# A change to a kernel

A Trainium2 kernel in raw Bass. Each change is traced through the code before it is run; then its result is given, and at the end why.

## The inputs

From the reference program:

~~~python
kernel_name = 'mk_metaformer_d1_conv_nchw1024_d4a4d3'
~~~

The reference program's inputs, by name, type and shape:

~~~text
x: float32 [1, 1024, 64, 64]
L0_conv_log_A: float32 [64]
L0_conv_dt_w: float32 [1, 64]
L0_conv_dt_b: float32 [1]
L0_conv_ln_w: float32 [64, 64]
L0_conv_ln_b: float32 [64, 64]
L0_ffn_in_proj_w: float32 [4096, 1024]
L0_ffn_conv1d_w: float32 [2048, 1, 4]
L0_ffn_conv1d_bias: float32 [2048]
L0_ffn_x_proj_w: float32 [96, 2048]
L0_ffn_dt_proj_w: float32 [2048, 64]
L0_ffn_dt_proj_bias: float32 [2048]
L0_ffn_A_log: float32 [2048, 16]
L0_ffn_D: float32 [2048]
L0_ffn_conv1d_b_w: float32 [2048, 1, 4]
L0_ffn_conv1d_b_bias: float32 [2048]
L0_ffn_x_proj_b_w: float32 [96, 2048]
L0_ffn_dt_proj_b_w: float32 [2048, 64]
L0_ffn_dt_proj_b_bias: float32 [2048]
L0_ffn_A_b_log: float32 [2048, 16]
L0_ffn_D_b: float32 [2048]
L0_ffn_out_proj_w: float32 [1024, 2048]
~~~

## The kernel

This version passes the check below. Parts that the changes do not touch are left out, as marked.

~~~python
from contextlib import ExitStack
import concourse.bass as bass
from concourse import mybir
F32 = mybir.dt.float32
ALU = mybir.AluOpType
ACT = mybir.ActivationFunctionType
P = 128
C = 1024
HW = 4096
ROW = 64
NT = HW // P
KT = C // P
DI = 2048
DB = DI // P
NS = 16
R = 64
XO = R + 2 * NS
T = 512
NCH = HW // T
TB = T // P
TAPS = 4
HALO = TAPS - 1
G = 4
NG = NS // G
NOUT = 6
PN = [2, 5, 8, 11]
VN = [n for n in range(NS) if n not in PN]
NV, NP = len(VN), len(PN)
NW = 4
EPS_C, EPS_HW, EPS_T = 1e-6, 1e-5, 1e-5
FMAX = 3.4028234663852886e38
LOAD = 16
NPAR = NS + 4
BIAS, BIAS_HIGH, BIAS_LOW, ONE = range(NS, NPAR)
def ds(start, n):
    return bass.ds(start, n)
def hold(eng, sem, value, passed):
    eng.wait_ge(sem, value)
    eng.sem_inc(passed, 1)
class Scope:
    def __init__(self, nc, stage):
        self.nc, self.stage, self.stack, self.sems = nc, stage, ExitStack(), []
    def __enter__(self):
        self.stack.__enter__()
        return self
    def __exit__(self, *a):
        self.stack.__exit__(*a)
        if self.sems:
            self.nc.clear_and_free_semaphores(self.sems)
            self.nc.all_engine_barrier()
    def sb(self, name, shape):
        return self.stack.enter_context(self.nc.sbuf_tensor(f"{self.stage}_{name}", shape, F32))
    def ps(self, name, shape):
        return self.stack.enter_context(self.nc.psum_tensor(f"{self.stage}_{name}", shape, F32))
    def sem(self, name):
        self.sems.append(self.nc.alloc_semaphore(f"{self.stage}_{name}"))
        return self.sems[-1]
    def block(self):
        return self.stack.enter_context(self.nc.Block())
def stage_channel_norm(nc, passed, xn, ident, mean_w, mean_ps, x_d):
    NX = 3
    FULL, LEFT = NT // NX, NT % NX
    with Scope(nc, "n1") as sc:
# ... lines 64 to 76 left out
        @block.gpsimd
        def _(pool):
            nc.gpsimd.memset(ident[:], 0.0).then_inc(const_ready, 1)
            pool.wait_ge(const_ready, 1)
            nc.gpsimd.affine_select(out=ident[:], in_=ident[:], compare_op=ALU.not_equal, fill=1.0, base=0,
                                    pattern=[[-1, P]], channel_multiplier=1).then_inc(const_ready, 1)
            nc.gpsimd.memset(mean_w[:], 1.0 / HW).then_inc(const_ready, 1)
            nc.gpsimd.memset(zero[:], 0.0).then_inc(const_ready, 1)
        @block.sync
        def _(sp):
            for i in range(NX):
                sp.dma_start(xin[:, i], x_v[:, :, i * P:(i + 1) * P]).then_inc(x_loaded[i], LOAD)
            def reload(j, i):
                sp.wait_ge(transposed, j * NX + i + 1)
                sp.dma_start(xin[:, i], x_v[:, :, ds(j * (NX * P) + (NX + i) * P, P)]).then_inc(x_loaded[i], LOAD)
            with sp.Fori(0, FULL - 1) as j:
                for i in range(NX):
                    reload(j, i)
            for i in range(LEFT):
                reload(FULL - 1, i)
# ... lines 97 to 101 left out
            def transpose(j, i):
                pe.wait_ge(x_loaded[i], (j + 1) * LOAD)
                pe.wait_ge(normalised, j * NX + i + 1)
                for k in range(KT):
                    last = nc.tensor.matmul(xt[:, i, k * P:(k + 1) * P], xin[:, i, k], ident[:], is_transpose=True,
                                            start=(k % 4 == 0), stop=(k % 4 == 3))
                last.then_inc(transposed, 1)
            def add_to_mean(j, i):
                pe.wait_ge(normalised, j * NX + i + NX + 1)
                for h in range(2):
                    nc.tensor.matmul(mean_ps[:, h * 512:(h + 1) * 512], mean_w[:],
                                     xn[:, ds(j * (NX * C) + i * C + h * 512, 512)], start=False, stop=False)
# ... lines 114 to 124 left out
        def _(dve):
            def statistics(j, i):
                dve.wait_ge(transposed, j * NX + i + 1)
                for h in range(2):
                    last = nc.vector.bn_stats(stats[:, i, h], xt[:, i, h * 512:(h + 1) * 512])
                last.then_inc(chain, 1)
                hold(dve, chain, j * (2 * NX) + i * 2 + 1, passed)
                nc.vector.bn_aggr(mv[:, i], stats[:, i].rearrange("p a b -> p (a b)")).then_inc(chain, 1)
                dve.wait_ge(chain, j * (2 * NX) + i * 2 + 2)
                nc.vector.tensor_scalar(mv[:, i, 1:2], mv[:, i, 1:2], EPS_C, None, ALU.add).then_inc(var_ready, 1)
            def normalise(j, i):
                dve.wait_ge(std_ready, j * NX + i + 1)
                nc.vector.reciprocal(rstd[:, i:i + 1], std[:, i:i + 1]).then_inc(inverted, 1)
                dve.wait_ge(inverted, j * NX + i + 1)
                nc.vector.tensor_scalar(xn[:, ds(j * (NX * C) + i * C, C)], xt[:, i], mv[:, i, 0:1],
                                        rstd[:, i:i + 1], ALU.subtract, ALU.mult).then_inc(normalised, 1)
            dve.sem_inc(normalised, NX)
            statistics(0, 0)
# ... lines 143 to 151 left out
        def _(act):
            def root(j, i):
                act.wait_ge(var_ready, j * NX + i + 1)
                nc.scalar.activation(std[:, i:i + 1], mv[:, i, 1:2], ACT.Sqrt).then_inc(std_ready, 1)
            with act.Fori(0, FULL) as j:
                for i in range(NX):
                    root(j, i)
            for i in range(LEFT):
                root(FULL, i)
def stage_pixel_variance(nc, xn, mean_w, mean_ps, rstd2):
    with Scope(nc, "n2") as sc:
# ... lines 163 to 168 left out
        @block.gpsimd
        def _(pool):
            nc.gpsimd.memset(zero[:], 0.0).then_inc(zero_ready, 1)
        @block.vector
        def _(dve):
            with dve.Fori(0, NT) as t:
                nc.vector.tensor_tensor(xn[:, ds(t * C, C)], xn[:, ds(t * C, C)], mean_ps[:],
                                        ALU.subtract).then_inc(centred, 1)
            dve.wait_ge(var_done, 1)
            nc.vector.tensor_scalar(rstd2[:], var_ps[:], EPS_HW, None, ALU.add).then_inc(chain, 1)
            dve.wait_ge(chain, 2)
            nc.vector.reciprocal(rstd2[:], rstd2[:]).then_inc(chain, 1)
        @block.scalar
        def _(act):
            with act.Fori(0, NT // 2) as j:
                for s in range(2):
                    act.wait_ge(zero_ready, 1)
                    act.wait_ge(summed, j * 2 + s + 1)
                    act.wait_ge(centred, j * 2 + s + 1)
                    nc.scalar.activation(sq[:, s], xn[:, ds(j * (2 * C) + s * C, C)], ACT.Square).then_inc(squared, 1)
            act.wait_ge(chain, 1)
            nc.scalar.activation(rstd2[:], rstd2[:], ACT.Sqrt).then_inc(chain, 1)
# ... lines 191 to 206 left out
def stage_channel_scan(nc, passed, xn, ident, rstd2, mv, x_d, lnw_d, lnb_d, dtw_d, dtb_d, loga_d):
    with Scope(nc, "n3") as sc:
# ... lines 209 to 218 left out
        par_loaded, x_loaded = sc.sem("par_loaded"), [sc.sem("x_loaded0"), sc.sem("x_loaded1")]
        scaled, normed, dt_done = sc.sem("scaled"), sc.sem("normed"), sc.sem("dt_done")
        ab_done, log_done, relu_done = sc.sem("ab_done"), sc.sem("log_done"), sc.sem("relu_done")
        sp_done, decay_done, scan_done = sc.sem("sp_done"), sc.sem("decay_done"), sc.sem("scan_done")
# ... lines 223 to 227 left out
        def _(sp):
            for dst, src in ((lnw, lnw_d), (lnb, lnb_d), (aneg, loga_d), (dtw, dtw_d), (dtb, dtb_d)):
                sp.dma_start(dst[:], src).then_inc(par_loaded, LOAD)
            for s in range(2):
                sp.dma_start(xin[:, s], x_v[:, :, s * P:(s + 1) * P]).then_inc(x_loaded[s], LOAD)
            with sp.Fori(0, NT // 2 - 1) as j:
                for s in range(2):
                    sp.wait_ge(transposed, j * 2 + s + 1)
                    sp.dma_start(xin[:, s], x_v[:, :, ds(j * (2 * P) + (2 + s) * P, P)]).then_inc(x_loaded[s], LOAD)
        @block.gpsimd
        def _(pool):
            with pool.Fori(0, NT) as t:
                nc.gpsimd.tensor_tensor(xn[:, ds(t * C, C)], xn[:, ds(t * C, C)], rstd2[:],
                                        ALU.mult).then_inc(scaled, 1)
        @block.vector
        def _(dve):
            nc.vector.memset(row_w[:], 0.0).then_inc(setup, 1)
            dve.wait_ge(setup, 1)
            for r in range(2):
                nc.vector.memset(row_w[r * ROW:(r + 1) * ROW, r * ROW:(r + 1) * ROW], 1.0).then_inc(setup, 1)
            dve.wait_ge(par_loaded, 5 * LOAD)
            dve.wait_ge(setup, 3)
            nc.vector.tensor_scalar(row_w[:], row_w[:], dtw[:], None, ALU.mult).then_inc(setup, 1)
            dve.sem_inc(added, 2)
            def affine(j):
                for s in range(2):
                    dve.wait_ge(scaled, j * 2 + s + 1)
                    nc.vector.tensor_scalar(xn[:, ds(j * (2 * C) + s * C, C)], xn[:, ds(j * (2 * C) + s * C, C)],
                                            lnw[:, ds(j * 2 + s, 1)], lnb[:, ds(j * 2 + s, 1)],
                                            ALU.mult, ALU.add).then_inc(normed, 1)
            def relu(j):
                for s in range(2):
                    dve.wait_ge(dt_done, j * 2 + s + 1)
                    dve.wait_ge(decay_done, j * 2 + s + 1)
                    nc.vector.tensor_scalar(sp_[:, s], dt_ps[:, s], dtb[:], 0.0, ALU.add,
                                            ALU.max).then_inc(relu_done, 1)
            def add_log(j):
                for s in range(2):
                    dve.wait_ge(log_done, j * 2 + s + 1)
                    dve.wait_ge(relu_done, j * 2 + s + 1)
                    nc.vector.tensor_tensor(sp_[:, s], sp_[:, s], mag[:, s], ALU.add).then_inc(sp_done, 1)
            def scan(j):
                for s in range(2):
                    dve.wait_ge(decay_done, j * 2 + s + 3)
                    dve.wait_ge(added, j * 2 + s + 1)
                    nc.vector.tensor_tensor_scan(scanned[:, s], decay[:, s], xn[:, ds(j * (2 * C) + s * C, C)], 0.0,
                                                 ALU.mult, ALU.add).then_inc(scan_done, 1)
                for s in range(2):
                    dve.wait_ge(scan_done, j * 2 + s + 3)
                    dve.wait_ge(transposed, j * 2 + s + 1)
                    nc.vector.tensor_tensor(xn[:, ds(j * (2 * C) + s * C, C)], scanned[:, s], xt[:, s],
                                            ALU.add).then_inc(added, 1)
                for s in range(2):
                    hold(dve, added, j * 2 + s + 3, passed)
                    for h in range(2):
                        last = nc.vector.bn_stats(stats[:, s, h], xn[:, ds(j * (2 * C) + s * C + h * 512, 512)])
                    last.then_inc(chain, 1)
                for s in range(2):
                    hold(dve, chain, j * 6 + s + 1, passed)
                    nc.vector.bn_aggr(mv_t[:, s], stats[:, s].rearrange("p a b -> p (a b)")).then_inc(chain, 1)
                for s in range(2):
                    dve.wait_ge(chain, j * 6 + s + 3)
                    nc.vector.tensor_copy(mv[:, ds(j * 4 + s * 2, 2)], mv_t[:, s]).then_inc(chain, 1)
            def step(j, before=True, after=True):
                if after:
                    affine(j + 1)
                relu(j)
                if before:
                    scan(j - 1)
                add_log(j)
# ... lines 298 to 304 left out
        def _(act):
            act.wait_ge(par_loaded, 5 * LOAD)
            nc.scalar.activation(aneg[:], aneg[:], ACT.Exp).then_inc(achain, 1)
            act.wait_ge(achain, 1)
            nc.scalar.mul(aneg[:], aneg[:], -1.0).then_inc(achain, 1)
# ... lines 310 to 312 left out
            with act.Fori(0, NT // 2) as j:
# ... lines 314 to 316 left out
                for s in range(2):
                    act.wait_ge(ab_done, j * 4 + s + 1)
                    nc.scalar.activation(mag[:, s], mag[:, s], ACT.Exp, scale=-1.0).then_inc(ab_done, 1)
                for s in range(2):
                    act.wait_ge(ab_done, j * 4 + s + 3)
                    nc.scalar.activation(mag[:, s], mag[:, s], ACT.Ln, bias=1.0).then_inc(log_done, 1)
                for s in range(2):
                    act.wait_ge(par_loaded, 5 * LOAD)
                    act.wait_ge(sp_done, j * 2 + s + 1)
                    act.wait_ge(scan_done, j * 2 + s + 1)
                    nc.scalar.activation(decay[:, s], sp_[:, s], ACT.Exp,
                                         scale=aneg[:, ds(j * 2 + s, 1)]).then_inc(decay_done, 1)
        @block.tensor
        def _(pe):
            def dt_rows(j, ahead):
                for s in range(2):
                    pe.wait_ge(normed, j * 2 + s + 1)
                    if ahead:
                        pe.wait_ge(ab_done, j * 4 - 4 + s + 1)
                    for h in range(2):
                        last = nc.tensor.matmul(dt_ps[:, s, h * 512:(h + 1) * 512], row_w[:],
                                                xn[:, ds(j * (2 * C) + s * C + h * 512, 512)], start=True, stop=True)
                    last.then_inc(dt_done, 1)
            def transpose(j):
                for s in range(2):
                    pe.wait_ge(x_loaded[s], (j + 1) * LOAD)
                    pe.wait_ge(added, j * 2 + s + 1)
                    for k in range(KT):
                        last = nc.tensor.matmul(xt[:, s, k * P:(k + 1) * P], xin[:, s, k], ident[:], is_transpose=True,
                                                start=(k % 4 == 0), stop=(k % 4 == 3))
                    last.then_inc(transposed, 1)
# ... lines 348 to 353 left out
def stage_token_norm(nc, xn, ident, mv, hnT_d, x1T_d, x_pad_d):
    with Scope(nc, "n4") as sc:
# ... lines 356 to 370 left out
        @block.gpsimd
        def _(pool):
            nc.gpsimd.memset(zero[:], 0.0).then_inc(zero_ready, 1)
            with pool.Fori(0, NT // 2) as j:
                for s in range(2):
                    pool.wait_ge(x_t, j * 2 + s + 1)
                    nc.gpsimd.tensor_copy(xs[:, s], xn[:, ds(j * (2 * C) + s * C, C)]).then_inc(x_moved, 1)
        @block.vector
        def _(dve):
            dve.sem_inc(x_copied, 2)
            nc.vector.tensor_scalar(rstd[:], mv3[:, :, 1], EPS_T, None, ALU.add).then_inc(chain, 1)
            dve.wait_ge(chain, 2)
            nc.vector.reciprocal(rstd[:], rstd[:]).then_inc(chain, 1)
            dve.wait_ge(chain, 3)
            nc.vector.scalar_tensor_tensor(nmr[:], mv3[:, :, 0], -1.0, rstd[:], ALU.mult,
                                           ALU.mult).then_inc(stats_ready, 1)
            with dve.Fori(0, NT // 2) as j:
                for s in range(2):
# ... lines 389 to 446 left out
def stage_scan(nc, rev, ident, hnT_d, win_d, wx_d, wdt_d, convp_d, par_d, skip_d,
# ... lines 448 to 450 left out
    with Scope(nc, name) as sc:
# ... lines 452 to 459 left out
        zero = sc.sb("zero", [P, T])
        proj = sc.sb("proj", [XO, T])
        bcast_b, bcast_c = sc.sb("bcast_b", [P, NS, T]), sc.sb("bcast_c", [P, NS, T])
        par, skip = sc.sb("par", [P, DB, 1 + NS]), sc.sb("skip", [P, 2, 1])
        prm, unit_prm = sc.sb("prm", [P, DB * NPAR]), sc.sb("unit_prm", [P, 2, NPAR])
        wdt = sc.sb("wdt", [R, 2, P])
        xc = sc.sb("xc", [P, 2, T])
        state = sc.sb("state", [P, DB * NS])
        v, dt = sc.sb("v", [P, T]), sc.sb("dt", [P, T])
        mag = sc.sb("mag", [P, T])
        delta, u, du, ud = (sc.sb(n, [P, 2, T]) for n in ("delta", "u", "du", "ud"))
        w = sc.sb("w", [P, NW, G, T])
        hc = sc.sb("hc", [P, NOUT, T])
        hs, hp = sc.sb("hs", [P, NP, T]), sc.sb("hp", [P, NP, T])
        y_out = sc.sb("y_out", [P, 2, TB, P])
        da = sc.ps("da", [P, 2, T])
        h = sc.ps("h", [P, 2, T])
        yT = sc.ps("yT", [P, TB, P])
        proj_ps = sc.ps("proj_ps", [P, T])
        dt_ps, in_ps = sc.ps("dt_ps", [P, T]), sc.ps("in_ps", [P, T])
        names = ("setup", "hn_loaded", "diag_done", "in_mm", "in_copied", "conv_mm", "xc_copied", "proj_mm",
                 "proj_closed", "proj_copied", "bc_stored", "dt_mm", "dt_read", "v_done", "mag_done", "ln_done", "delta_done",
                 "par_loaded", "prm_step", "unit_prm_done", "u_done", "du_done", "ud_done", "exp_done", "w_done", "scan_done", "hc_done", "h_saved",
                 "hc_used", "hp_done", "hp_used", "yT_copied", "stored", "passed")
        S = {n: sc.sem(n) for n in names}
        b_loaded, c_loaded = [sc.sem(f"b_loaded{g}") for g in range(NG)], [sc.sem(f"c_loaded{g}") for g in range(NG)]
        a_in, p_in, b_in, win_in = ([sc.sem(f"{n}{s}") for s in range(2)] for n in ("a_in", "p_in", "b_in", "win_in"))
        NA = 3
        NPL = 2
        NB = 1
        SCR = 4 * NW - 3
        def t0(k):
            return (NCH - 1) * T - k * T if rev else k * T
        def col(k):
            return t0(k) + HALO
        def flip(ap):
            return ap[:, ::-1] if rev else ap
        last_col = 0 if rev else T - 1
        def h_slot(n):
            if n in PN:
                return hs[:, PN.index(n)]
            return h[:, VN.index(n) % 2]
        def state_at(j, s, end, n):
            if end and s == 1:
                return state[:, n:n + 1]
            return state[:, ds(j * (2 * NS) + (s + 1) * NS + n, 1)]
        def state_before(j, s, n):
            return state[:, ds(j * (2 * NS) + s * NS + n, 1)]
        x_at = 0 if rev else HALO
        tap_at = [HALO - k if rev else k for k in range(TAPS)]
        def chunks(eng, pair, between, prologue):
            prologue()
            with eng.Fori(0, DB // 2) as j:
                pair(eng, j, j, a=True, b=False)
            between()
            with eng.Fori(0, NCH - 1) as k:
                with eng.Fori(0, DB // 2 - 1) as j:
                    pair(eng, k * (DB // 2) + j, j, a=True, b=True, k=k)
                pair(eng, k * (DB // 2) + DB // 2 - 1, DB // 2 - 1, a=True, b=True, k=k, end=True)
            with eng.Fori(0, DB // 2 - 1) as j:
                pair(eng, (NCH - 1) * (DB // 2) + j, j, a=False, b=True, k=NCH - 1)
            pair(eng, NCH * (DB // 2) - 1, DB // 2 - 1, a=False, b=True, k=NCH - 1, end=True)
        def a_pair(m, b):
            return m + DB // 2 if b else m
        LATE = 3
        IN_AT, IN2_AT, CONV, PROJ, SKIP = (0, 2), (8, 11), 5, 11, 11
        POOL_AT = [5, 8, 11, 14]
# ... lines 527 to 532 left out
        def _(sp):
            def load_win(s, db):
                sp.dma_start(win[:, s], win_d[ds(db, 1)].rearrange("o p k d -> (o p) k d")).then_inc(win_in[s], LOAD)
            def load_hn(k):
                sp.dma_start(hn[:], hnT_d.rearrange("(k p) t -> p k t", p=P)[:, :, ds(t0(k), T)]
                             ).then_inc(S["hn_loaded"], LOAD)
            def load_a(s, db, k, with_win=True):
                if first and with_win:
                    load_win(s, db)
                if first:
                    halo = x[:, s, T:T + HALO]
                    sp.dma_start(halo, x_pad_d[ds(db * P, P), ds(col(k) + T, HALO)]).then_inc(a_in[s], LOAD)
                else:
                    sp.dma_start(x[:, s], x_pad_d[ds(db * P, P), ds(t0(k), T + HALO)]).then_inc(a_in[s], LOAD)
                sp.dma_start(wx[:, s], wx_d[ds(db, 1)].rearrange("o p k -> (o p) k")).then_inc(a_in[s], LOAD)
                sp.dma_start(convp[:, s], convp_d[ds(db, 1)].rearrange("o p k -> (o p) k")).then_inc(a_in[s], LOAD)
            def load_p(s, u_, db):
                sp.dma_start(wdt[:, s], wdt_d[ds(db, 1)].rearrange("o p k -> (o p) k")).then_inc(p_in[s], LOAD)
                sp.dma_start(xc[:, s], xc_d[ds(u_, 1)].rearrange("o p k -> (o p) k")).then_inc(p_in[s], LOAD)
            def load_b(s, u_, db):
                sp.dma_start(skip[:, s], skip_d[ds(db, 1)].rearrange("o p k -> (o p) k")).then_inc(b_in[s], LOAD)
                if not first:
                    load_win(s, db)
# ... lines 556 to 571 left out
            def pair(eng, m, j, a, b, k=None, end=False, more=True):
                n = stores[a, b]
                ma = a_pair(m, b)
                ka = 0 if not b else k + 1
                start = base[a, b] + (m * (2 * n) if b and a or not b else (m - (NCH - 1) * (DB // 2)) * (2 * n))
                for s in range(2):
                    if not b and first and not end:
                        hold(sp, S["in_mm"], ma * 2 + s + 1, S["passed"])
                        load_win(s, j * 2 + s + 2)
                for s in range(2):
                    db = j * 2 + s
                    ua, ub = ma * 2 + s, m * 2 + s
                    db2 = s if end else db + 2
                    nxt2 = b and (a or not end)
                    if nxt2:
                        hold(sp, S["du_done"], ub + 1, S["passed"])
                        load_p(s, ub + 2, db2)
                    if b:
                        hold(sp, S["yT_copied"], ub + 1, S["passed"])
                        sp.dma_start(yT_d[ds(ub, 1)].rearrange("o p t d -> (o p) t d"),
                                     y_out[:, 1 - s]).then_inc(S["stored"], LOAD)
                    if a:
                        if first:
                            hold(sp, S["in_copied"], ua + 3, S["passed"])
                            sp.dma_start(x_pad_d[ds(db * P, P), ds(col(ka), T)],
                                         x[:, s, x_at:x_at + T]).then_inc(S["stored"], LOAD)
                    if a and b and end and s == 0 and (more or not first):
                        hold(sp, S["in_mm"], (ua if first else ub) + 2, S["passed"])
                        load_hn(k + 2 if first else k + 1)
                    if a:
                        hold(sp, S["xc_copied"], ua + 3, S["passed"])
                        sp.dma_start(xc_d[ds(ua, 1)].rearrange("o p k -> (o p) k"),
                                     xc_out[:, s]).then_inc(S["stored"], LOAD)
                    if a and b and end and s == 1:
                        broadcast(k + 1, ub)
                    if b:
                        if not first:
                            hold(sp, S["in_copied"], ub + 3, S["passed"])
                            sp.dma_start(z_d[ds(db * P, P), ds(t0(k), T)],
                                         z_out[:, s]).then_inc(S["stored"], LOAD)
                    hold(sp, S["stored"], start * LOAD + (s + 1) * n * LOAD, S["passed"])
                    if a:
                        hold(sp, S["proj_mm"], ua + 1, S["passed"])
                    if b:
                        hold(sp, S["exp_done"], ub * NS + (2 * NS + 1), S["passed"])
                        hold(sp, S["ud_done"], ub + 3, S["passed"])
                    if nxt2 and a and (more or not end):
                        load_a(s, db2, ka + 1 if end else ka)
                    if nxt2:
                        load_b(s, ub + 2, db2)
            def between():
                for s in range(2):
                    load_p(s, s, s)
                for s in range(2):
                    load_b(s, s, s)
                broadcast(0, hn_chunk=1 if first else 0)
                for s in range(2):
                    load_a(s, s, 1)
            sp.dma_start(par[:], par_d.rearrange("u p k -> p u k")).then_inc(S["par_loaded"], LOAD)
            if first:
                load_hn(0)
# ... lines 633 to 652 left out
        def _(pe):
            def dt_matmul(s, loads):
                pe.wait_ge(p_in[s], loads)
                nc.tensor.matmul(dt_ps[:], wdt[:, s], proj[0:R, :], start=True, stop=True).then_inc(S["dt_mm"], 1)
            def in_proj(s, ma, m, chunk_loads, i0, i1, bank=in_ps[:]):
                if i0 == 0:
                    pe.wait_ge(win_in[s], (ma + 1 if first else m + 1) * LOAD)
                    pe.wait_ge(S["hn_loaded"], chunk_loads)
                for i in range(i0, i1):
                    last = nc.tensor.matmul(bank, win[:, s, i], hn[:, i], start=(i == 0), stop=(i == KT - 1))
                if i1 == KT:
                    last.then_inc(S["in_mm"], 1)
            def convolution(s, ma, bank=dt_ps[:]):
                pe.wait_ge(S["diag_done"], ma * (2 * TAPS) + s * TAPS + TAPS)
                if first:
                    pe.wait_ge(S["in_copied"], ma * 2 + s + 3)
                else:
                    pe.wait_ge(a_in[s], (ma + 1) * (NA * LOAD))
                for i in range(TAPS):
                    last = nc.tensor.matmul(bank, diag[:, s, i], x[:, s, tap_at[i]:tap_at[i] + T], start=(i == 0),
                                            stop=(i == TAPS - 1))
                last.then_inc(S["conv_mm"], 1)
            def projection(s, ma):
                pe.wait_ge(S["xc_copied"], ma * 2 + s + 3)
                nc.tensor.matmul(proj_ps[0:XO, :], wx[:, s], xc_out[:, s], start=False,
                                 stop=False).then_inc(S["proj_mm"], 1)
            def open_projection():
                nc.tensor.matmul(proj_ps[0:XO, :], zero[:, 0:XO], zero[:], start=True, stop=False)
            def close_projection():
                nc.tensor.matmul(proj_ps[0:XO, :], zero[:, 0:XO], zero[:], start=False,
                                 stop=True).then_inc(S["proj_closed"], 1)
            def pair(eng, m, j, a, b, k=None, end=False):
# ... lines 685 to 696 left out
                for s in range(2):
# ... lines 698 to 704 left out
                    for n in range(NS):
                        if n in POOL_AT:
                            i = POOL_AT.index(n)
                            pe.wait_ge(S["hp_done"], m * (2 * NP) + s * NP + i + 1 + NP)
                            for tb in range(TB):
                                last = nc.tensor.matmul(yT[:, tb], hp[:, i, tb * P:(tb + 1) * P], ident[:],
# ... lines 711 to 746 left out
                        if n == SKIP:
                            pe.wait_ge(S["ud_done"], ub + 3)
                            for tb in range(TB):
                                nc.tensor.matmul(yT[:, tb], ud[:, s, tb * P:(tb + 1) * P], ident[:],
                                                 is_transpose=True, start=False, stop=False)
                        if n in VN:
                            i = VN.index(n)
                            pe.wait_ge(S["hc_done"], m * (2 * NV) + s * NV + i + 3)
                            if i == 0:
                                pe.wait_ge(S["yT_copied"], ub + 1)
# ... lines 757 to 761 left out
            def between():
                close_projection()
                pe.wait_ge(S["proj_copied"], 1)
                dt_matmul(0, NPL * LOAD)
                open_projection()
            def prologue():
                pe.sem_inc(S["hc_used"], NOUT)
                pe.sem_inc(S["hp_used"], NP)
                pe.sem_inc(S["conv_mm"], 2)
                pe.wait_ge(S["setup"], 3)
                open_projection()
# ... lines 773 to 775 left out
        def _(act):
            def load_prm(s, db):
                nc.scalar.activation(unit_prm[:, s], prm[:, ds(db * NPAR, NPAR)], ACT.Copy
                                     ).then_inc(S["unit_prm_done"], 1)
            def dt_read(s, b_p1):
                act.wait_ge(S["unit_prm_done"], b_p1)
                act.wait_ge(S["dt_mm"], b_p1)
                nc.scalar.activation(dt[:], dt_ps[:], ACT.Identity, bias=unit_prm[:, s, BIAS:BIAS + 1]
                                     ).then_inc(S["dt_read"], 1)
            def exp_step(s, b_p1):
                act.wait_ge(S["v_done"], b_p1)
                nc.scalar.activation(mag[:], v[:], ACT.Exp, bias=unit_prm[:, s, BIAS_LOW:BIAS_LOW + 1]
                                     ).then_inc(S["mag_done"], 1)
            def ln_step(s, b_p1):
                act.wait_ge(S["mag_done"], b_p1)
                nc.scalar.activation(mag[:], mag[:], ACT.Ln, bias=unit_prm[:, s, ONE:ONE + 1]).then_inc(S["ln_done"], 1)
            def delta_step(s, b_p1):
                act.wait_ge(S["ln_done"], b_p1)
                if not isinstance(b_p1, int):
                    act.wait_ge(S["du_done"], b_p1 - 1)
                nc.scalar.activation(delta[:, s], mag[:], ACT.Identity, bias=unit_prm[:, s, BIAS_HIGH:BIAS_HIGH + 1]
                                     ).then_inc(S["delta_done"], 1)
            def in_copy(s, ma, m, bank=in_ps[:]):
                act.wait_ge(S["in_mm"], (ma if first else m) * 2 + s + 1)
                if first:
                    act.wait_ge(a_in[s], (ma + 1) * (NA * LOAD))
                    out = x[:, s, x_at:x_at + T]
                else:
                    act.wait_ge(b_in[s], (m + 1) * (NB * LOAD))
                    out = z_out[:, s]
                nc.scalar.activation(out, bank, ACT.Copy).then_inc(S["in_copied"], 1)
            def xc_copy(s, ma, bank=dt_ps[:]):
                act.wait_ge(a_in[s], (ma + 1) * (NA * LOAD))
                act.wait_ge(S["conv_mm"], ma * 2 + s + 3)
                nc.scalar.activation(xc_out[:, s], bank, ACT.Identity,
                                     bias=convp[:, s, TAPS:TAPS + 1]).then_inc(S["xc_copied"], 1)
            def proj_copy(chunk):
                act.wait_ge(S["proj_closed"], chunk + 1)
                nc.scalar.activation(proj[:], proj_ps[0:XO, :], ACT.Copy).then_inc(S["proj_copied"], 1)
            def yT_copy(s, b):
                act.wait_ge(S["hc_used"], b * NV + NOUT)
                nc.scalar.activation(y_out[:, s], yT[:], ACT.Copy).then_inc(S["yT_copied"], 1)
            def diagonal(s, ma):
                act.wait_ge(a_in[s], (ma + 1) * (NA * LOAD))
                act.wait_ge(S["conv_mm"], ma * 2 + s + 1)
                for i in range(TAPS):
                    nc.scalar.activation(diag[:, s, i], ident[:], ACT.Copy,
                                         scale=convp[:, s, i:i + 1]).then_inc(S["diag_done"], 1)
            def save(j, s, end, n):
                if n < 2:
                    nc.scalar.activation(state_before(j, s, NS - 2 + n), h_slot(NS - 2 + n)[:, last_col:last_col + 1],
                                         ACT.Copy).then_inc(S["h_saved"], 1)
                else:
                    nc.scalar.activation(state_at(j, s, end, n - 2), h_slot(n - 2)[:, last_col:last_col + 1],
                                         ACT.Copy).then_inc(S["h_saved"], 1)
            def pair(eng, m, j, a, b, k=None, end=False):
                ma = a_pair(m, b)
                if not b:
                    for s in range(2):
                        diagonal(s, ma)
                        if first:
                            in_copy(s, ma, m, h[:, s])
                    for s in range(2):
                        xc_copy(s, ma, da[:, s])
                    return
                for s in range(2):
                    nxt = a or not (end and s == 1)
                    late = a and end and s == 1
                    with_in = a or not first
                    b_p1 = m * 2 + s + 2
                    read_at, exp_at, ln_at, delta_at, ud_at = (7, 8, 10, 10, 11) if late else (4, 5, 7, 8, 10)
                    for n in range(NS):
                        act.wait_ge(S["scan_done"], m * 32 + (s * 16 + n - 1 + SCR))
                        save(j, s, end, n)
                        if n == 0:
                            act.wait_ge(S["delta_done"], m * 2 + s + 1)
                            act.wait_ge(b_in[s], (m + 1) * (NB * LOAD))
                        nc.scalar.activation(da[:, n % 2], delta[:, s], ACT.Exp,
                                             scale=unit_prm[:, s, n:n + 1]).then_inc(S["exp_done"], 1)
                        if a and n == 1 and not late:
                            diagonal(s, ma)
                        if n == 2:
                            yT_copy(1 - s, m * 2 + s)
                        if nxt and n == 3:
                            load_prm(1 - s, 0 if end and s == 1 else j * 2 + s + 1)
                        if nxt and n == read_at:
                            dt_read(1 - s, b_p1)
                        if nxt and n == exp_at:
                            exp_step(1 - s, b_p1)
                        if with_in and not (end and s == 1) and n == 7:
                            in_copy(s, ma, m)
                        if nxt and n == ln_at:
                            ln_step(1 - s, b_p1)
                        if nxt and n == delta_at:
                            delta_step(1 - s, b_p1)
                        if n == ud_at:
                            act.wait_ge(S["u_done"], m * 2 + s + 1)
                            nc.scalar.activation(ud[:, s], u[:, s], ACT.Copy,
                                                 scale=skip[:, s]).then_inc(S["ud_done"], 1)
                        if a and not late and n == 10:
                            xc_copy(s, ma)
                        if a and end and s == 0 and n == 13:
                            diagonal(1, ma)
                        if with_in and end and s == 0 and n == 15:
                            in_copy(1, ma, m)
                        if late and n == 4:
                            xc_copy(1, ma)
                        if late and n == 5:
                            proj_copy(k + 1)
            def between():
                proj_copy(0)
                act.wait_ge(S["setup"], 4)
                load_prm(0, 0)
                dt_read(0, 1)
                exp_step(0, 1)
                ln_step(0, 1)
                delta_step(0, 1)
            def prologue():
                act.sem_inc(S["in_copied"], 2)
                act.sem_inc(S["xc_copied"], 2)
                act.sem_inc(S["exp_done"], NS + 1)
                act.sem_inc(S["ud_done"], 2)
                nc.scalar.preload_act_table_set("natural_log_exp_and_others")
                act.wait_ge(S["setup"], 3)
                prm_v = prm[:].rearrange("p (u k) -> p u k", k=NPAR)
                act.wait_ge(S["par_loaded"], LOAD)
                nc.scalar.activation(prm_v[:, :, 0:NS], par[:, :, 1:1 + NS], ACT.Exp).then_inc(S["prm_step"], 1)
                nc.scalar.activation(prm_v[:, :, BIAS], par[:, :, 0], ACT.Copy).then_inc(S["prm_step"], 1)
                nc.scalar.activation(prm_v[:, :, BIAS_HIGH], par[:, :, 0], ACT.Relu).then_inc(S["prm_step"], 1)
                act.wait_ge(S["prm_step"], 3)
                nc.scalar.mul(prm_v[:, :, 0:NS], prm_v[:, :, 0:NS], -1.0).then_inc(S["prm_step"], 1)
                nc.scalar.activation(prm_v[:, :, ONE], prm_v[:, :, BIAS_HIGH], ACT.Exp, scale=-1.0
                                     ).then_inc(S["prm_step"], 1)
                act.wait_ge(S["prm_step"], 6)
            chunks(act, pair, between, prologue)
            act.wait_ge(S["stored"], all_stores * LOAD)
            yT_copy(1, NCH * DB)
        @block.gpsimd
        def _(pool):
            def clip_v(b):
                hold(pool, S["dt_read"], b + 1, S["passed"])
                nc.gpsimd.tensor_scalar(v[:], dt[:], 1.0, 1e-5, ALU.min, ALU.max).then_inc(S["v_done"], 1)
            def scan_input(s, b, p_loads):
                pool.wait_ge(p_in[s], p_loads)
                hold(pool, S["ud_done"], b + 1, S["passed"])
                nc.gpsimd.tensor_scalar(u[:, s], xc[:, s], 10.0, -10.0, ALU.min, ALU.max).then_inc(S["u_done"], 1)
                pool.wait_ge(S["u_done"], b + 1)
                pool.wait_ge(S["delta_done"], b + 1)
                nc.gpsimd.tensor_tensor(du[:, s], delta[:, s], u[:, s], ALU.mult).then_inc(S["du_done"], 1)
            def weigh_b(s, b, g, chunk, single=False):
                pool.wait_ge(S["du_done"], b + 1)
                pool.wait_ge(b_loaded[g], chunk * LOAD + LOAD)
                pool.wait_ge(S["scan_done"], b * NS + (g * G + G - NW * G + SCR))
                if single:
                    for i in range(G):
                        nc.gpsimd.tensor_tensor(w[:, g, i], du[:, s], bcast_b[:, g * G + i],
                                                ALU.mult).then_inc(S["w_done"], 1)
                else:
                    nc.gpsimd.tensor_tensor(w[:, g], du[:, s].unsqueeze(1).to_broadcast([P, G, T]),
                                            bcast_b[:, g * G:(g + 1) * G], ALU.mult).then_inc(S["w_done"], G)
            def weigh_c(b, i, chunk):
                n = PN[i]
                pool.wait_ge(c_loaded[n // G], chunk * LOAD + LOAD)
                pool.wait_ge(S["scan_done"], b * NS + (n + 1 + SCR))
                pool.wait_ge(S["hp_used"], b * NP + i + 1)
                nc.gpsimd.tensor_tensor(hp[:, i], hs[:, i], bcast_c[:, n], ALU.mult).then_inc(S["hp_done"], 1)
            def pair(eng, m, j, a, b, k=None, end=False):
                if not b:
                    return
                for s in range(2):
                    ub = m * 2 + s
                    nxt = a or not (end and s == 1)
                    late = a and end and s == 1
                    k2 = k + 1 if late else k
                    p_loads = (m + s) * (NPL * LOAD) + NPL * LOAD
                    weigh_b(s, ub, 2, k)
                    if nxt and not late:
                        clip_v(ub + 1)
                    weigh_c(ub, 0, k)
                    weigh_b(s, ub, 3, k)
                    if late:
                        clip_v(ub + 1)
                    weigh_c(ub, 1, k)
                    if late or not nxt:
                        weigh_c(ub, 2, k)
                    if nxt:
                        scan_input(1 - s, ub + 1, p_loads)
                        if not late:
                            weigh_c(ub, 2, k)
                        weigh_b(1 - s, ub + 1, 0, k2, single=late)
                    weigh_c(ub, 3, k)
                    if nxt:
                        weigh_b(1 - s, ub + 1, 1, k2)
            def between():
                clip_v(0)
                scan_input(0, 0, NPL * LOAD)
                weigh_b(0, 0, 0, 0, single=True)
                weigh_b(0, 0, 1, 0)
            def prologue():
                pool.sem_inc(S["hp_done"], NP)
                nc.gpsimd.memset(zero[:], 0.0).then_inc(S["setup"], 1)
                nc.gpsimd.memset(state[:], 0.0).then_inc(S["setup"], 1)
            chunks(pool, pair, between, prologue)
        @block.vector
        def _(dve):
            def slot_free(b, n):
                if n in PN:
                    dve.wait_ge(S["hp_done"], b * NP + (PN.index(n) + 1))
                else:
                    dve.wait_ge(S["hc_done"], b * NV + VN.index(n) + 1)
            def pair(eng, m, j, a, b, k=None, end=False):
                ma = a_pair(m, b)
                for s in range(2):
                    if not b:
                        continue
                    def scan(n):
                        p = s * NS + n
                        dve.wait_ge(S["exp_done"], m * 32 + (p + 1 + NS + 1))
                        if n < G or n % G == 0:
                            dve.wait_ge(S["w_done"], m * 32 + (s * 16 + (n + 1 if n < G else n + G)))
                        slot_free(m * 2 + s, n)
                        nc.vector.tensor_tensor_scan(flip(h_slot(n)), flip(da[:, n % 2]),
                                                     flip(w[:, n // G, n % G]),
                                                     state_at(j, s, end, n), ALU.mult,
                                                     ALU.add).then_inc(S["scan_done"], 1)
                    def weigh(n):
                        p, i = s * NS + n, s * NV + VN.index(n)
                        dve.wait_ge(c_loaded[n // G], k * LOAD + LOAD)
                        dve.wait_ge(S["scan_done"], m * 32 + p + 1 + SCR)
                        dve.wait_ge(S["hc_used"], m * (2 * NV) + i + 1)
                        if a or not end or s == 0 or n < NS - 2:
                            dve.wait_ge(S["h_saved"], m * (2 * NS) + (s * NS + n + 3))
                        nc.vector.tensor_tensor(hc[:, i % NOUT], h_slot(n), bcast_c[:, n],
                                                ALU.mult).then_inc(S["hc_done"], 1)
                    for n in range(NS):
                        scan(n)
                        if n in PN:
                            weigh(n - 2)
                            weigh(n - 1)
                        if n in (NS - 3, NS - 1):
                            weigh(n - 1)
                            weigh(n)
            def between():
                dve.wait_ge(S["setup"], 3)
                dve.wait_ge(S["proj_copied"], 1)
                nc.vector.memset(h[:], 0.0).then_inc(S["setup"], 1)
            def prologue():
                dve.sem_inc(S["scan_done"], SCR)
                dve.sem_inc(S["hc_done"], 2)
                nc.vector.memset(yT[:], 0.0).then_inc(S["setup"], 1)
                prm_v = prm[:].rearrange("p (u k) -> p u k", k=NPAR)
                dve.wait_ge(S["prm_step"], 3)
                nc.vector.tensor_tensor(prm_v[:, :, BIAS_LOW], prm_v[:, :, BIAS], prm_v[:, :, BIAS_HIGH],
                                        ALU.subtract).then_inc(S["prm_step"], 1)
            chunks(dve, pair, between, prologue)
def stage_out(nc, passed, ident, yf_d, yb_d, z_d, wout_d, x1T_d, out_d):
    with Scope(nc, "out") as sc:
# ... lines 1033 to 1045 left out
        STEPS = 6
        block = sc.block()
        def chunks(eng, prepare, project, ahead=0):
            def step(c, g, q):
                q2 = q + ahead
                if q2 < KT:
                    prepare(c + 1, 1 - g, q2)
                elif not (isinstance(c, int) and c + 2 == NCH):
                    prepare(c + 2, g, q2 - KT)
                project(c, g, q)
            for q in range(KT):
                prepare(0, 0, q)
            for q in range(ahead):
                prepare(1, 1, q)
            with eng.Fori(0, NCH // 2 - 1) as i:
                for g in range(2):
                    for q in range(KT):
                        step(i * 2 + g, g, q)
            for q in range(KT):
                step(NCH - 2, 0, q)
            for q in range(KT):
                project(NCH - 1, 1, q)
# ... lines 1068 to 1071 left out
            def prepare(c, g, q):
                for s in range(2):
                    db = 2 * q + s
                    hold(sp, gated, c * DB + db + 1, passed)
                    sp.dma_start(yf[:, s], yf_d[ds(c * DB + db + 1, 1)].rearrange("o p t d -> (o p) (t d)")
                                 ).then_inc(y_loaded[s], LOAD)
                    sp.dma_start(yb[:, s], yb_d[ds((NCH - 1) * DB + db + 1 - c * DB, 1)]
                                 .rearrange("o p t d -> (o p) (t d)")).then_inc(y_loaded[s], LOAD)
                    sp.dma_start(z[:, s], z_d[db * P:(db + 1) * P, ds(c * T, T)]).then_inc(y_loaded[s], LOAD)
                if isinstance(c, int) and c == 0:
                    sp.dma_start(wout[:, q], wout_d[q]).then_inc(w_loaded, LOAD)
            def project(c, g, q):
                s = q % 2
                hold(sp, o_done, c * KT + q + 1, passed)
                sp.dma_start(x1[:, s], x1T_d[q * P:(q + 1) * P, ds(c * T, T)]).then_inc(x_loaded[s], LOAD)
                hold(sp, o_done, c * KT + q + 3, passed)
                sp.dma_start(out_d[q * P:(q + 1) * P, ds(c * T, T)], o[:, s]).then_inc(o_stored[s], LOAD)
# ... lines 1089 to 1091 left out
        @block.gpsimd
        def _(pool):
            nc.gpsimd.memset(zero[:], 0.0).then_inc(const_ready, 1)
            nc.gpsimd.memset(one[:], 1.0).then_inc(const_ready, 1)
            nc.gpsimd.memset(minus[:], -1.0).then_inc(const_ready, 1)
            def prepare(c, g, q):
                for s in range(2):
                    pool.wait_ge(y_loaded[s], c * (KT * 3 * LOAD) + (q + 1) * 3 * LOAD)
                    nc.gpsimd.tensor_tensor(yf[:, s], yf[:, s], yb[:, s], ALU.add).then_inc(summed, 1)
            chunks(pool, prepare, lambda c, g, q: None)
        @block.scalar
        def _(act):
            def prepare(c, g, q):
                for s in range(2):
                    act.wait_ge(y_loaded[s], c * (KT * 3 * LOAD) + (q + 1) * 3 * LOAD)
                    nc.scalar.activation(sz[:, s], z[:, s], ACT.Silu).then_inc(silu_done, 1)
            chunks(act, prepare, lambda c, g, q: None)
        @block.tensor
        def _(pe):
            def prepare(c, g, q):
                for s in range(2):
                    u = 2 * q + s
                    pe.wait_ge(summed, c * DB + u + 1)
                    pe.wait_ge(gated, c * DB + u + 1)
                    for tb in range(TB):
                        last = nc.tensor.matmul(yt_ps[:, s, tb * P:(tb + 1) * P], yf[:, s, tb * P:(tb + 1) * P],
                                                ident[:], is_transpose=True, start=(tb == 0), stop=(tb == TB - 1))
                    last.then_inc(yt_done, 1)
            def project(c, g, q):
                if q == 0:
                    pe.wait_ge(w_loaded, KT * LOAD)
                    pe.wait_ge(gated, c * DB + DB + 2)
                pe.wait_ge(o_read, c * KT + q + 1)
                for b in range(DB):
                    last = nc.tensor.matmul(o_ps[:, q % 2], wout[:, q, b], yg[:, g, b], start=(b == 0),
                                            stop=(b == DB - 1))
                last.then_inc(o_mm, 1)
            chunks(pe, prepare, project)
        @block.vector
        def _(dve):
# ... lines 1132 to 1135 left out
            def prepare(c, g, q):
                for s in range(2):
                    u = 2 * q + s
                    dve.wait_ge(yt_done, c * DB + u + 1)
                    dve.wait_ge(silu_done, c * DB + u + 1)
                    nc.vector.tensor_tensor(yg[:, g, u], yt_ps[:, s], sz[:, s], ALU.mult).then_inc(gated, 1)
            def project(c, g, q):
                s = q % 2
                def after(step):
                    hold(dve, o_step, c * (KT * STEPS) + (q * STEPS + step), passed)
# ... lines 1146 to 1159 left out
                dve.wait_ge(x_loaded[s], c * (KT // 2 * LOAD) + (q // 2 + 1) * LOAD)
                nc.vector.tensor_tensor(o[:, s], o[:, s], x1[:, s], ALU.add).then_inc(o_done, 1)
            chunks(dve, prepare, project)
def metaformer(nc, x, dt_w, dt_b, log_a, ln_w, ln_b, winx, winz, wout, wx, wdt, convp, par, skip, out):
    def scratch(name, shape):
        return nc.dram_tensor(name, shape, F32).ap()
# ... lines 1166 to 1189 left out
def kernel(**inputs):
# ... lines 1191 to 1194 left out
    def tiles(a, n):
        return a.reshape(n, P, a.shape[1] // P, P).transpose(0, 3, 2, 1)
    def per_block(*cols):
        return np.concatenate([c.reshape(DB, P, -1) for c in cols], axis=2)
# ... lines 1199 to 1218 left out
    ap = {n: nc.dram_tensor(n, a.shape, F32, kind="ExternalInput").ap() for n, a in arrays.items()}
    out = nc.dram_tensor("out", (C, HW), F32, kind="ExternalOutput").ap()
# ... lines 1221 to 1226 left out
~~~

## The check

Each version is built for the chip and then run in the instruction-level simulator with its race detector on. The run must end, and the outputs must be finite and agree with the reference within bounds. A version can fail by a data race, a semaphore race, a deadlock, NaN or inf, wrong values, a read of memory that it has not written, or a refusal by the build. The simulator fills memory that was never written with NaN and refuses most reads of bytes that still belong to an earlier tile. The race detector takes semaphore waits and drains, with what follows from them, as order. Queue order serves between TensorE's matmuls and transposes, except in the row-tile case below; on another engine it does not order a compute instruction's write after an earlier compute instruction's read, whatever the distance. It also counts as data races, when nothing orders them, two engines on one PSUM bank and 32-partition quadrant, reads included; two matmuls from different row tiles of one tiling mode into one bank and quadrant; and two Pool instructions in which different Q7 cores both read or both write the same 16 partitions, the cores being counted from each operand's start partition. A wait on an engine's compute instruction covers its earlier compute instructions. Most reads of SBUF or PSUM bytes last written under another tensor's name are refused, padding included.

## Change 1, to the kernel above

~~~diff
--- before.py
+++ after.py
@@ -26,6 +26,7 @@
 PN = [2, 5, 8, 11]
 VN = [n for n in range(NS) if n not in PN]
 NV, NP = len(VN), len(PN)
+XN = 11
 NW = 4
 EPS_C, EPS_HW, EPS_T = 1e-6, 1e-5, 1e-5
 FMAX = 3.4028234663852886e38
@@ -472,6 +473,7 @@
         hc = sc.sb("hc", [P, NOUT, T])
         hs, hp = sc.sb("hs", [P, NP, T]), sc.sb("hp", [P, NP, T])
         y_out = sc.sb("y_out", [P, 2, TB, P])
+        da_x = sc.sb("da_x", [P, T])
         da = sc.ps("da", [P, 2, T])
         h = sc.ps("h", [P, 2, T])
         yT = sc.ps("yT", [P, TB, P])
@@ -479,7 +481,7 @@
         dt_ps, in_ps = sc.ps("dt_ps", [P, T]), sc.ps("in_ps", [P, T])
         names = ("setup", "hn_loaded", "diag_done", "in_mm", "in_copied", "conv_mm", "xc_copied", "proj_mm",
                  "proj_closed", "proj_copied", "bc_stored", "dt_mm", "dt_read", "v_done", "mag_done", "ln_done", "delta_done",
-                 "par_loaded", "prm_step", "unit_prm_done", "u_done", "du_done", "ud_done", "exp_done", "w_done", "scan_done", "hc_done", "h_saved",
+                 "par_loaded", "prm_step", "unit_prm_done", "u_done", "x_done", "du_done", "ud_done", "exp_done", "w_done", "scan_done", "hc_done", "h_saved",
                  "hc_used", "hp_done", "hp_used", "yT_copied", "stored", "passed")
         S = {n: sc.sem(n) for n in names}
         b_loaded, c_loaded = [sc.sem(f"b_loaded{g}") for g in range(NG)], [sc.sem(f"c_loaded{g}") for g in range(NG)]
@@ -821,11 +823,13 @@
                 for i in range(TAPS):
                     nc.scalar.activation(diag[:, s, i], ident[:], ACT.Copy,
                                          scale=convp[:, s, i:i + 1]).then_inc(S["diag_done"], 1)
-            def save(j, s, end, n):
+            def save(b, j, s, end, n):
                 if n < 2:
                     nc.scalar.activation(state_before(j, s, NS - 2 + n), h_slot(NS - 2 + n)[:, last_col:last_col + 1],
                                          ACT.Copy).then_inc(S["h_saved"], 1)
                 else:
+                    if n - 2 == XN:
+                        act.wait_ge(S["x_done"], b + 1)
                     nc.scalar.activation(state_at(j, s, end, n - 2), h_slot(n - 2)[:, last_col:last_col + 1],
                                          ACT.Copy).then_inc(S["h_saved"], 1)
             def pair(eng, m, j, a, b, k=None, end=False):
@@ -846,11 +850,11 @@
                     read_at, exp_at, ln_at, delta_at, ud_at = (7, 8, 10, 10, 11) if late else (4, 5, 7, 8, 10)
                     for n in range(NS):
                         act.wait_ge(S["scan_done"], m * 32 + (s * 16 + n - 1 + SCR))
-                        save(j, s, end, n)
+                        save(m * 2 + s, j, s, end, n)
                         if n == 0:
                             act.wait_ge(S["delta_done"], m * 2 + s + 1)
                             act.wait_ge(b_in[s], (m + 1) * (NB * LOAD))
-                        nc.scalar.activation(da[:, n % 2], delta[:, s], ACT.Exp,
+                        nc.scalar.activation(da_x[:] if n == XN else da[:, n % 2], delta[:, s], ACT.Exp,
                                              scale=unit_prm[:, s, n:n + 1]).then_inc(S["exp_done"], 1)
                         if a and n == 1 and not late:
                             diagonal(s, ma)
@@ -933,8 +937,16 @@
                 else:
                     nc.gpsimd.tensor_tensor(w[:, g], du[:, s].unsqueeze(1).to_broadcast([P, G, T]),
                                             bcast_b[:, g * G:(g + 1) * G], ALU.mult).then_inc(S["w_done"], G)
+            def scan_x(j, s, end, b):
+                pool.wait_ge(S["exp_done"], b * NS + (XN + 1 + NS + 1))
+                pool.wait_ge(S["w_done"], b * NS + (XN // G * G + G))
+                pool.wait_ge(S["hp_done"], b * NP + (PN.index(XN) + 1))
+                nc.gpsimd.tensor_tensor_scan(flip(h_slot(XN)), flip(da_x[:]), flip(w[:, XN // G, XN % G]),
+                                             state_at(j, s, end, XN), ALU.mult, ALU.add).then_inc(S["x_done"], 1)
             def weigh_c(b, i, chunk):
                 n = PN[i]
+                if n == XN:
+                    pool.wait_ge(S["x_done"], b + 1)
                 pool.wait_ge(c_loaded[n // G], chunk * LOAD + LOAD)
                 pool.wait_ge(S["scan_done"], b * NS + (n + 1 + SCR))
                 pool.wait_ge(S["hp_used"], b * NP + i + 1)
@@ -962,8 +974,10 @@
                         scan_input(1 - s, ub + 1, p_loads)
                         if not late:
                             weigh_c(ub, 2, k)
+                    scan_x(j, s, end, ub)
+                    weigh_c(ub, 3, k)
+                    if nxt:
                         weigh_b(1 - s, ub + 1, 0, k2, single=late)
-                    weigh_c(ub, 3, k)
                     if nxt:
                         weigh_b(1 - s, ub + 1, 1, k2)
             def between():
@@ -990,6 +1004,9 @@
                         continue
                     def scan(n):
                         p = s * NS + n
+                        if n == XN:
+                            dve.sem_inc(S["scan_done"], 1)
+                            return
                         dve.wait_ge(S["exp_done"], m * 32 + (p + 1 + NS + 1))
                         if n < G or n % G == 0:
                             dve.wait_ge(S["w_done"], m * 32 + (s * 16 + (n + 1 if n < G else n + G)))
~~~

### Trace

1. The hunks in order.
 - Constant `XN = 11`, a member of `PN` with index 3.
 - New SBUF tile `da_x` [P, 512] fp32, 2 KiB per partition.
 - New semaphore `x_done` in `names`.
 - `save` gains `b` and waits on `x_done` when `n - 2 == XN`.
 - The exponential for n=11 writes `da_x` instead of `da[:, 1]`.
 - Pool gains `scan_x`; `weigh_c` for n=11 waits on `x_done`.
 - Pool's pair calls `scan_x` and `weigh_c(ub, 3)` before `weigh_b(1 - s, ub + 1, 0, ...)`.
 - DVE's `scan(11)` becomes `dve.sem_inc(S["scan_done"], 1); return`.

2. Space and legality. The growth is 2 KiB and part of the allocation is left out, so no sum is formed. `scan_x` reads `da_x`, `w[:, 2, 3]` and one `state` column and writes `hs[:, 3]`. All are SBUF; moving the exponential out of PSUM `da` was needed, because GpSimd cannot touch PSUM. Whether GpSimd runs this scan, the Trainium skill does not say. That stays a smaller risk.

3. Who writes the operands of `scan_x`? `exp_done` starts at NS+1 = 17. The n=11 exponential of b=0 brings it to 29, and the wait is 11+1+16+1 = 29. For b=1 both are 45. `w_done` is awaited at b*16 + 8 + 4: 12 for b=0, which is the end of group 2. The state column was saved by ScalarE in an earlier chunk (or memset, `setup`), and the much later exponential wait covers that save. These reads are ordered.

4. Are `da_x`, `hs[:, 3]` and `w[:, 2]` overwritten too soon? The next write of `da_x` is n=11 of b+1. ScalarE has by then passed `x_done >= b + 1` at n=13 of b. `scan_x(b+1)` waits `hp_done >= (b+1)*4 + 4`; with the 4 from the prologue that is `weigh_c(b, 3)` finished. ScalarE's save of `hs[:, 3]` precedes the n=11 exponential of b+1, on which `scan_x` waits. `weigh_b(b+1, 2)` overwrites `w[:, 2]` after Pool has passed the `x_done` wait in `weigh_c(b, 3)`. Those lines close the reuse.

5. Does Pool's new order make a cycle? `scan_x(b)` needs the n=11 exponential, which needs `scan_done` through scan 9. `scan_input(b+1)` needs `delta_done`, produced at n=8 (n=10 when late). ScalarE blocks on `x_done` only at n=13. `weigh_b(b+1, 0)` now follows `weigh_c(b, 3)`, but DVE needs it first for scan 0 of b+1. `weigh_c(b, 3)` waits `hp_used >= b*4 + 4`, which with the prologue's 4 means the previous block's uses on TensorE; those do not need group 0 of b+1. Parts of TensorE's `pair` are left out, but the printed waits show no cycle. In the last block `nxt` is false and `scan_x`, `weigh_c(3)` are still issued once. Counts of `x_done` are one per b.

6. What does `scan_done` now mean? It starts at SCR = 13. For b=0, scans 0 to 9 bring it to 23, scan 10 to 24, and the substitute increment to 25. In the old code all of these rode on the scans themselves and came in order. The new line is a bare `dve.sem_inc`, with no engine work carrying it. Does anything make it follow scan 10?

7. DVE's stream around it is scan(8), weigh(6), weigh(7), scan(9), scan(10), `sem_inc`, weigh(9), weigh(10). The last `scan_done` wait before the increment is in weigh(7): 7+1+13 = 21, which covers scan 7. The waits in scan(9) and scan(10) are on `exp_done` and `hc_done`. The exponential for n=10 waits `scan_done >= 10-1+13 = 22`, so scan 8 is complete once scan(10) is released. `slot_free` for n=10 waits on an earlier `weigh`. VN.index(10) is 7, so the value is 8; with 2 preset it means weigh of VN item 5, n=7. Nothing waits for scan 9 or scan 10.

8. By the Trainium skill's PSUM page, a sequencer-only semaphore operation waits only for earlier instructions to be dispatched, not completed. The increment can therefore fire while scan 9 or 10 is streaming. With scans 0 to 9 complete and scan 10 running, `scan_done` is 13+10+1 = 24, the value meant for scan 10. With 9 still running it is 23, the value meant for scan 9.

9. Which waits take the false value? On ScalarE at n=12, `act.wait_ge(S["scan_done"], 12-1+13 = 24)` guards `save` of `h_slot(10)` and the write of `da[:, 0]`, which scan 10 reads. On DVE, `weigh(10)` waits for 10+1+13 = 24 and reads `h_slot(10)`. At n=11, ScalarE waits for 23 and saves from scan 9. Each can be met by the bare increment in place of a scan's. The same holds in later blocks: for b=1 the n=12 wait is 40, reached by 13+16+10 completed plus the bare one.

10. Could the earlier bare increments show the pattern to be safe? `dve.sem_inc(S["scan_done"], SCR)` stands in the prologue before any scan, so no instruction increment is pending beside it. `hold` increments `passed`, after a wait, on a separate semaphore. Neither places a bare increment behind unfinished increments of the same semaphore. The suspicion of step 6 stands.

11. Ranking. The foremost fault is the unordered increment of `scan_done` at n=11, met in the first block: waits at 23 and 24 can be satisfied by different increments. The accesses to `da[:, 0]` and `h_slot(10)` behind those waits are also exposed as data races, a consequence of the same line. Pool support for the scan is a smaller doubt, as is a detector that takes the increment as ordered behind the scans. The forecast is a semaphore race.

Verdict before the run: it fails with a semaphore race (chance of passing: 17 in 100).

### Result

The version was refused by the build.

~~~text
ValueError: I-5085: Engine Pool is invalid for TensorScalarPtr instruction. Must be DVE. A tensor_tensor_scan runs only on the Vector engine (DVE), and the compiler refuses the program. Use nc.vector.tensor_tensor_scan
  line 992, in _: chunks(pool, pair, between, prologue)
  line 519, in chunks: pair(eng, k * (DB // 2) + j, j, a=True, b=True, k=k)
  line 977, in pair: scan_x(j, s, end, ub)
  line 944, in scan_x: nc.gpsimd.tensor_tensor_scan(flip(h_slot(XN)), flip(da_x[:]), flip(w[:, XN // G, XN % G]),
~~~

## Why change 1 failed

Another version passed the same check. Against the failing version (the hunks that bear on the fault; 5 others are left out):

~~~diff
--- before.py
+++ after.py
@@ -473,7 +472,6 @@
         hc = sc.sb("hc", [P, NOUT, T])
         hs, hp = sc.sb("hs", [P, NP, T]), sc.sb("hp", [P, NP, T])
         y_out = sc.sb("y_out", [P, 2, TB, P])
-        da_x = sc.sb("da_x", [P, T])
         da = sc.ps("da", [P, 2, T])
         h = sc.ps("h", [P, 2, T])
         yT = sc.ps("yT", [P, TB, P])
@@ -937,16 +933,8 @@
                 else:
                     nc.gpsimd.tensor_tensor(w[:, g], du[:, s].unsqueeze(1).to_broadcast([P, G, T]),
                                             bcast_b[:, g * G:(g + 1) * G], ALU.mult).then_inc(S["w_done"], G)
-            def scan_x(j, s, end, b):
-                pool.wait_ge(S["exp_done"], b * NS + (XN + 1 + NS + 1))
-                pool.wait_ge(S["w_done"], b * NS + (XN // G * G + G))
-                pool.wait_ge(S["hp_done"], b * NP + (PN.index(XN) + 1))
-                nc.gpsimd.tensor_tensor_scan(flip(h_slot(XN)), flip(da_x[:]), flip(w[:, XN // G, XN % G]),
-                                             state_at(j, s, end, XN), ALU.mult, ALU.add).then_inc(S["x_done"], 1)
             def weigh_c(b, i, chunk):
                 n = PN[i]
-                if n == XN:
-                    pool.wait_ge(S["x_done"], b + 1)
                 pool.wait_ge(c_loaded[n // G], chunk * LOAD + LOAD)
                 pool.wait_ge(S["scan_done"], b * NS + (n + 1 + SCR))
                 pool.wait_ge(S["hp_used"], b * NP + i + 1)
@@ -974,10 +962,8 @@
                         scan_input(1 - s, ub + 1, p_loads)
                         if not late:
                             weigh_c(ub, 2, k)
-                    scan_x(j, s, end, ub)
+                        weigh_b(1 - s, ub + 1, 0, k2, single=late)
                     weigh_c(ub, 3, k)
-                    if nxt:
-                        weigh_b(1 - s, ub + 1, 0, k2, single=late)
                     if nxt:
                         weigh_b(1 - s, ub + 1, 1, k2)
             def between():
@@ -1004,9 +990,6 @@
                         continue
                     def scan(n):
                         p = s * NS + n
-                        if n == XN:
-                            dve.sem_inc(S["scan_done"], 1)
-                            return
                         dve.wait_ge(S["exp_done"], m * 32 + (p + 1 + NS + 1))
                         if n < G or n % G == 0:
                             dve.wait_ge(S["w_done"], m * 32 + (s * 16 + (n + 1 if n < G else n + G)))
~~~

The build stopped while tracing the Pool block: `pair` calls `scan_x(j, s, end, ub)`, and `scan_x` issues `nc.gpsimd.tensor_tensor_scan(flip(h_slot(XN)), flip(da_x[:]), flip(w[:, XN // G, XN % G]), ...)`. The rule comes from the message: "Engine Pool is invalid for TensorScalarPtr instruction. Must be DVE", and "A tensor_tensor_scan runs only on the Vector engine (DVE)". No shape, address or semaphore value plays a part. Moving the n=11 exponential from PSUM `da` to the SBUF tile `da_x` met the bar on GpSimd access to PSUM, but it left the choice of engine as it was.

The call named in the message sits in the pair for `a=True, b=True`, reached from the `Fori` in `chunks`; the earlier pair with `b=False` returns before `scan_x`.

The repair removes `scan_x`, its call, `da_x`, `x_done` and the early `return` in DVE's `scan`, so n=11 is again scanned by `nc.vector.tensor_tensor_scan` like every other n. That is a cure for the refusal: the illegal instruction is gone.

On a chip. The build refuses this version, so no program exists and nothing reaches a chip.

The trace in hindsight. Step 2 went wrong. It said "Whether GpSimd runs this scan, the Trainium skill does not say" and filed it as "a smaller risk"; step 11 then ranked a semaphore race first. A refusal comes before any run, so the engine question had to be ranked by when it is met. The printed code gave a hint: both existing scans, in `stage_channel_scan` and `stage_scan`, are `nc.vector.tensor_tensor_scan`, while Pool has only elementwise, memset, copy and `affine_select` work. That hint is no proof; the engine rule itself is stated by the message.

The semaphore fault of steps 6 to 9 was not run. Its counts recount correctly: `SCR` is 13, and the wait at n=12 is 24. Its premise, that a bare `dve.sem_inc` may fire before scan 10 completes, rests on the Trainium skill's PSUM page. The passing version lacks it, since n=11 again increments `scan_done` on the scan. In step 7, `weigh` of n=7 is VN index 5, as said.

To carry over. When a change moves a `tensor_tensor_scan` from `nc.vector` to `nc.gpsimd`, check first that the new engine accepts that instruction, before tracing its semaphores; operands in SBUF do not make it legal there.
